# A change to a kernel

A Trainium2 kernel in raw Bass. Each change is traced through the code before it is run; then its result is given, and at the end why.

## The inputs

From the reference program:

~~~python
kernel_name = 'mk_xattn_ffn_d4_seqx_r4_f731e7'
~~~

The reference program's inputs, by name, type and shape:

~~~text
x: float32 [2, 1024, 256]
ctx_1024: float32 [2, 64, 256]
itok_BxS_8_8191: int32 [2, 1024]
itok_BxS2_1_8191: int32 [2, 64]
mask_BxSxS2_if1: int32 [2, 1024, 64]
L0_xattn_w_cq: float32 [256]
L0_xattn_b_cq: float32 []
L0_xattn_w_c: float32 [256]
L0_xattn_b_c: float32 []
L0_xattn_w_q: float32 [256]
L0_xattn_b_q: float32 []
L0_xattn_W_l: float32 [256, 1024]
L0_xattn_b_l: float32 [256]
L0_ffn_wqkv: float32 [2, 256, 1536]
L0_ffn_q_scale: float32 [2, 64]
L0_ffn_k_scale: float32 [2, 64]
L0_ffn_wo: float32 [2, 512, 256]
L0_ffn_ln_g: float32 [2, 256]
L0_ffn_ln_b: float32 [2, 256]
L0_ffn_w1: float32 [2, 256, 1364]
L0_ffn_b1: float32 [2, 1364]
L0_ffn_w2: float32 [2, 682, 256]
L0_ffn_b2: float32 [2, 256]
L1_ffn_w_router: float32 [8, 256]
L1_ffn_w_gate: float32 [512, 256]
L1_ffn_w_down: float32 [8, 256, 512]
L2_xattn_w_q: float32 [256, 256]
L2_xattn_b_q: float32 [256]
L2_xattn_w_k: float32 [256, 256]
L2_xattn_b_k: float32 [256]
L2_xattn_w_v: float32 [256, 256]
L2_xattn_b_v: float32 [256]
L2_xattn_w_o: float32 [256, 256]
L2_xattn_b_o: float32 [256]
L2_ffn_clip_x: float32 [1]
L2_ffn_clip_down: float32 [1]
L2_ffn_w_gate: float32 [704, 256]
L2_ffn_w_up: float32 [704, 256]
L2_ffn_w_down: float32 [256, 704]
L3_xattn_W_q: float32 [256, 256]
L3_xattn_W_k: float32 [256, 256]
L3_xattn_W_v: float32 [256, 256]
L3_xattn_W_o: float32 [256, 256]
L3_ffn_gate_w: float32 [256, 8]
L3_ffn_w1: float32 [8, 256, 512]
L3_ffn_w2: float32 [8, 512, 256]
~~~

## The kernel

This version passes the check below. Parts that the changes do not touch are left out, as marked.

~~~python
from contextlib import ExitStack
import numpy as np
import concourse.bass as bass
from concourse import mybir
ALU = mybir.AluOpType
ACT = mybir.ActivationFunctionType
AX = mybir.AxisListType
F32 = mybir.dt.float32
BF16 = mybir.dt.bfloat16
I32 = mybir.dt.int32
U32 = mybir.dt.uint32
P = 128
BATCH, SEQ, D = 2, 1024, 256
CTX = 64
# ... lines 15 to 18 left out
MASKED = -1e30
# ... lines 20 to 22 left out
        self.sem, self.base, self.per = sem, LIFT, 0
# ... lines 24 to 26 left out
    def at(self, turn, k=1):
        return turn * self.per + (self.base + k)
    def before(self, turn, k=1):
# ... lines 30 to 34 left out
        self.sem = sem
    def begin(self, engine):
        self.engine, self.n = engine, 0
        engine.sem_clear(self.sem)
    def link(self, instruction):
        self.n += 1
        instruction.then_inc(self.sem, 1)
        self.engine.wait_ge(self.sem, self.n)
# ... lines 43 to 56 left out
        self.cT_psum = new("cT_psum")
        self.c_ready = new("c_ready")
        self.cT_ready = new("cT_ready")
        self.prep_psum = new("prep_psum")
        self.c_kept = new("c_kept")
        self.scores_psum = new("scores_psum")
        self.max_ready = new("max_ready")
        self.probs_ready = new("probs_ready")
# ... lines 65 to 75 left out
        self.sums_psum = new("sums_psum")
# ... lines 77 to 108 left out
        self.logits_psum = new("logits_psum")
        self.routed = new("routed")
        self.placed = new("placed")
# ... lines 112 to 122 left out
        self.hidden_psum = new("hidden_psum")
        self.gate_done = new("gate_done")
        self.hidden_ready = new("hidden_ready")
        self.bias_added = new("bias_added")
        self.ones_set = new("ones_set")
# ... lines 128 to 140 left out
def build(nc, dram, out):
    with ExitStack() as ctx:
        def sem(name):
            return ctx.enter_context(nc.semaphore(name))
# ... lines 145 to 193 left out
def begin(per, *signals):
    for n in signals:
        n.each(per)
# ... lines 197 to 291 left out
        self.given, self.loaded, self.all = given, e.dma_sem(f"{stage}_loaded"), 16 * len(given)
# ... lines 293 to 348 left out
def l0_xattn(e, given, x_loaded, ffn):
    nc, s, d, ps = e.nc, e.s, e.dram, e.ps
    with ExitStack() as ctx:
# ... lines 352 to 384 left out
        C_BANK, SCORES, MIX, MIX_T, OUT, PROBS_T = 0, 1, 2, 4, 5, 7
# ... lines 386 to 393 left out
        with nc.Block(no_gpsimd_drain=True) as block:
# ... lines 395 to 408 left out
            def _(pe):
# ... lines 410 to 415 left out
                def transposes(it):
                    pe.wait_ge(s.c_ready.sem, s.c_ready.at(it))
                    pe.wait_ge(s.cT_ready.sem, s.cT_ready.before(it))
# ... lines 419 to 421 left out
                    mm.then_inc(s.cT_psum.sem, 1)
                def scores(it):
                    pe.wait_ge(s.cT_ready.sem, s.cT_ready.at(it))
                    pe.wait_ge(s.probs_ready.sem, s.probs_ready.before(it, 2))
                    pe.matmul(ps[SCORES][:, 0:BATCH * CTX], e.ones[:], q_bias[:], start=True, stop=False, skip_group_check=True)
                    for b in range(BATCH):
                        own = slice(b * CTX, (b + 1) * CTX)
# ... lines 429 to 440 left out
                def mix(it):
                    pe.wait_ge(s.probsT_ready.sem, s.probsT_ready.at(it))
                    pe.wait_ge(s.mix_ready.sem, s.mix_ready.before(it))
                    for b in range(BATCH):
                        own = slice(b * CTX, (b + 1) * CTX)
# ... lines 446 to 455 left out
                def project(it):
                    pe.wait_ge(s.x_done.sem, s.x_done.before(it))
                    for b in range(BATCH):
                        own = slice(b * CTX, (b + 1) * CTX)
# ... lines 460 to 465 left out
                def first(one, two, three):
# ... lines 467 to 469 left out
                    pe.wait_ge(s.ones_set.sem, s.ones_set.at(0))
# ... lines 471 to 493 left out
            def _(act_):
                def copy_c(it):
                    act_.wait_ge(s.cT_psum.sem, s.cT_psum.at(it))
                    act_.wait_ge(s.scores_psum.sem, s.scores_psum.before(it))
                    act_.wait_ge(s.cT_kept.sem, s.cT_kept.before(it))
                    nc.scalar.copy(e.cT[:].rearrange("p b c n -> p (b c n)"), ps[C_BANK]).then_inc(s.cT_ready.sem, 1)
                def exp(it):
                    act_.wait_ge(s.max_ready.sem, s.max_ready.at(it))
                    act_.wait_ge(s.probsT_psum.sem, s.probsT_psum.before(it))
                    for b in range(BATCH):
                        nc.scalar.activation(a[:, b, :], ps[SCORES][:, b * CTX:(b + 1) * CTX], ACT.Exp,
                                             bias=nmax[:, bass.ds(it + b * TILES, 1)],
                                             accum_out=a_sum[:, bass.ds(it + b * TILES, 1)]).then_inc(s.probs_ready.sem, 1)
# ... lines 507 to 536 left out
            def _(v):
                def normal(it):
                    v.wait_ge(s.cT_psum.sem, s.cT_psum.before(it))
# ... lines 540 to 544 left out
                    c.then_inc(s.c_ready.sem, 1)
                def maxima(it):
                    v.wait_ge(s.scores_psum.sem, s.scores_psum.at(it))
                    v.tensor_reduce(nmax[:].rearrange("p (b t) -> p b t", b=BATCH)[:, :, bass.ds(it, 1)],
                                    ps[SCORES][:, 0:BATCH * CTX].rearrange("p (b n) -> p b n", b=BATCH), AX.X, ALU.max, negate=True)\
                     .then_inc(s.max_ready.sem, 1)
                def divide(it):
                    v.wait_ge(s.probs_ready.sem, s.probs_ready.at(it, 2))
                    dve.link(v.reciprocal(a_rec[:].unsqueeze(2), a_sum[:].rearrange("p (b t) -> p b t", b=BATCH)[:, :, it:it + 1]))
                    v.tensor_tensor(a[:], a[:], a_rec[:].unsqueeze(2).broadcast_to((P, BATCH, CTX)), ALU.mult).then_inc(s.scaled.sem, 1)
# ... lines 555 to 568 left out
                def queries():
# ... lines 570 to 575 left out
                    v.wait_ge(s.prep_psum.sem, s.prep_psum.at(0))
# ... lines 577 to 609 left out
            def _(p):
                pool.begin(p)
                p.memset(e.ones[:], 1.0).then_inc(s.ones_set.sem, 1)
                pool.link(p.memset(e.neg_half[:], -0.5))
                group_stats_pool(e, p, 0)
                for it in range(TILES):
                    p.wait_ge(s.c_ready.sem, s.c_ready.at(it))
# ... lines 617 to 619 left out
                    p.wait_ge(s.cT_ready.sem, s.cT_ready.at(it))
# ... lines 621 to 634 left out
        with nc.Block(no_gpsimd_drain=True) as block:
            @block.vector
            def _(v):
                dve.begin(v)
                v.tensor_reduce(top[:], nmax[:].rearrange("p (b t) -> p b t", b=BATCH), AX.X, ALU.min, negate=True)\
                 .then_inc(s.max_ready.sem, 1)
                turned_maximum_dve(e, v, gtop[:], gtop_row[:], BATCH, 2)
                v.tensor_scalar(ngtop[:], ps[2][:, P:P + BATCH], -1.0, None, ALU.mult).then_inc(s.max_ready.sem, 1)
                v.wait_ge(s.sums_psum.sem, s.sums_psum.at(0, 1))
                v.tensor_copy(weighted[:], ps[1][:, 0:D]).then_inc(s.mix_ready.sem, 1)
                dve.link(v.reciprocal(rden[:], ps[0][:, 0:BATCH]))
                v.wait_ge(s.sums_psum.sem, s.sums_psum.at(0, 2))
# ... lines 647 to 653 left out
            def _(act_):
                act_.wait_ge(s.max_ready.sem, s.max_ready.at(0, 2))
# ... lines 656 to 658 left out
                ex.then_inc(s.probs_ready.sem, 1)
# ... lines 660 to 669 left out
            def _(pe):
                pe.wait_ge(s.cT_kept.sem, s.cT_kept.base)
                turned_maximum_pe(e, pe, top[:], gtop_row[:], BATCH, 2)
                pe.wait_ge(s.probs_ready.sem, s.probs_ready.at(0))
# ... lines 674 to 680 left out
                mm.then_inc(s.sums_psum.sem, 1)
                pe.wait_ge(s.mix_ready.sem, s.mix_ready.at(0))
                for ch in range(DCH):
                    for b in range(BATCH):
                        own = slice(b * P // BATCH, (b + 1) * P // BATCH)
                        mm = pe.matmul(ps[3 + b][:, ch:ch + 1], weighted[own, ch * P:(ch + 1) * P], e.ones[own, 0:1],
                                       start=ch == 0, stop=True, skip_group_check=True)
                mm.then_inc(s.sums_psum.sem, 1)
        for n in (s.allreduce, s.maxima_turned, s.maximum_spread, s.probs_ready, s.sums_psum, s.max_ready, s.mix_ready):
            n.close()
HEADS, DH = 8, 64
# ... lines 692 to 703 left out
    for at, first, n in ((0, 0, FULL), (FULL, HID, FULL), (2 * FULL, FULL, LAST), (2 * FULL + GATES_AT, HID + FULL, LAST)):
# ... lines 705 to 714 left out
class AttentionEnd:
# ... lines 716 to 730 left out
    def add(self, v, t):
        e, dve, own = self.e, self.e.chain["dve"], self.e.x[:, t::TILES, :]
# ... lines 733 to 740 left out
        v.tensor_tensor(e.mean_var[:, t::TILES, :], e.mean_var[:, t::TILES, :],
                        e.zero_eps[:].unsqueeze(1).broadcast_to((P, BATCH, 2)), ALU.add).then_inc(self.added.sem, 1)
# ... lines 743 to 748 left out
def l0_ffn(e, ffn):
    nc, s, d, ps = e.nc, e.s, e.dram, e.psum
    dve, act, pool = (e.chain[n] for n in ("dve", "act", "pool"))
    with ExitStack() as ctx:
# ... lines 753 to 800 left out
        before = AttentionEnd(e, ffn)
# ... lines 802 to 838 left out
        with nc.Block(no_gpsimd_drain=True) as block:
# ... lines 840 to 850 left out
            def _(p):
# ... lines 852 to 865 left out
                def widened(m):
                    p.wait_ge(s.rden_ready.sem, s.rden_ready.at(m.turn, m.k))
                    p.wait_ge(s.mixT_psum.sem, s.mixT_psum.at(m.turn, m.k - 1))
                    p.tensor_tensor(rden_wide[:].rearrange("p (h x) -> p h x", x=DH), rden[:, m.b, :].unsqueeze(2).broadcast_to((P, HEADS, DH)),
                                    e.ones[:, 0:1].unsqueeze(2).broadcast_to((P, HEADS, DH)), ALU.mult).then_inc(s.rden_wide.sem, 1)
# ... lines 871 to 914 left out
            def _(pe):
# ... lines 916 to 938 left out
                def scores(m):
                    pe.wait_ge(s.qT_ready.sem, s.qT_ready.at(m.turn, m.k))
                    pe.wait_ge(s.kT_ready.sem, s.kT_ready.at(m.turn, m.k))
                    for g in range(2):
                        if g == 1:
                            pe.wait_ge(s.h2T_ready.sem, s.h2T_ready.at(m.turn, m.k - 1))
                        for half in range(2):
                            for n in range(2):
                                own, j = slice(n * DH, (n + 1) * DH), 2 * g + half
# ... lines 948 to 951 left out
                def probs_transposed(m):
                    for j in range(4):
                        pe.wait_ge(s.probs_ready.sem, s.probs_ready.at(m.turn, 4 * (m.k - 1) + j + 1))
# ... lines 955 to 1081 left out
            def _(a):
# ... lines 1083 to 1114 left out
                def probs(m):
                    for slot in range(HEADS):
# ... lines 1117 to 1120 left out
                        if slot % 2:
                            ex.then_inc(s.probs_ready.sem, 1)
# ... lines 1123 to 1184 left out
            def _(v):
# ... lines 1186 to 1237 left out
                def maxima(m):
# ... lines 1239 to 1242 left out
                    v.wait_ge(s.probs_ready.sem, s.probs_ready.at(m.turn, 4 * (m.k - 2)))
# ... lines 1244 to 1247 left out
                    for j in range(4):
# ... lines 1249 to 1252 left out
                        for half in range(2):
                            slot = 2 * j + half
                            low = v.tensor_tensor_reduce(work[:, m.b, slot, :], ps[:, SCORES + j, half * 2 * P:(half + 1) * 2 * P], mask,
                                                         scale[:, m.b, slot:slot + 1], HUGE, ALU.add, ALU.min, accum_out=bias[:, m.b, slot:slot + 1])
                        low.then_inc(s.bias_ready.sem, 1)
# ... lines 1258 to 1260 left out
                def reciprocals(m):
                    v.wait_ge(s.probs_ready.sem, s.probs_ready.at(m.turn, 4 * m.k))
# ... lines 1263 to 1293 left out
                def gated(m, pair):
# ... lines 1295 to 1297 left out
                    for j in (2 * pair, 2 * pair + 1):
                        col, of = 2 * DCH + j, 2 * (j % 2) * P
                        own = units(j)
# ... lines 1301 to 1393 left out
        end(turns, *four, s.scores_psum, s.probs_ready, s.probsT_psum, s.bias_ready, s.pT_act, s.pT_dve, s.hid_psum, s.gate_ready, s.ff_ready)
# ... lines 1395 to 1403 left out
CHOICES = 2
ITEMS = ALL_TILES * CHOICES
WIDTH = 3
CAPACITY_TILES = -(-CAPACITY // P)
DROPPING_TILES = EXPERTS * CAPACITY_TILES
# ... lines 1409 to 1411 left out
def expert_constants():
    rows = [np.arange(MAX_TILES + 1) * P, np.arange(P) - (P - 1), np.arange(ITEMS) + 1, np.arange(EXPERTS) * CAPACITY_TILES * P]
    at = np.cumsum([0] + [len(r) for r in rows])
    return np.concatenate(rows), [slice(int(a), int(b)) for a, b in zip(at[:-1], at[1:])]
class Moe(Ahead):
    def __init__(self, e, ctx, stage, router, *weights):
# ... lines 1418 to 1420 left out
        self.const = sb("constants", [P, len(expert_constants()[0])])
        self.p_col = sb("p_col", [P, 1])
        self.tri32 = sb("tri32", [P, P])
        self.weights = [sb(n, shape) for n, shape, _ in weights]
        super().__init__(e, stage, [(self.router[:, :, 0:EXPERTS], router), (self.number, "expert_number"), (self.const, "expert_constants"),
                                    (self.p_col, "p_col"), (self.tri32, "tri")] + [(w, of) for w, (_, _, of) in zip(self.weights, weights)])
PAIRS = ALL_TILES // 2
class Plan:
    def __init__(self, e, ctx, stage, n_tiles, row_width):
        sb = memory(e, ctx, stage)
        self.c_all = sb("c_all", [P, ALL_TILES, D])
        self.weights = sb("weights", [P, ITEMS])
        self.token = sb("token", [P, n_tiles], U32)
        self.to_pair = sb("to_pair", [P, n_tiles], U32)
        self.rows = sb("rows", [P, n_tiles, row_width])
        self.expert_of = sb("expert_of", [P, n_tiles], I32)
        self.table = e.nc.dram_tensor(f"{stage}_table", (ALL_TILES * P, row_width), F32).ap()
        self.pairs = e.nc.dram_tensor(f"{stage}_pairs", (P * ITEMS, D), F32).ap()
        self.in_pairs = self.pairs.rearrange("(p i) d -> p i d", i=ITEMS)
        self.table_kept = e.dma_sem(f"{stage}_table_kept")
        self.cleared = e.dma_sem(f"{stage}_cleared")
# ... lines 1442 to 1447 stand in the diff
        sb = memory(e, ctx, stage)
        E8 = EXPERTS
        every = (P, ALL_TILES, E8)
        self.cT = sb("cT", [P, ALL_TILES, DCH, P])
        self.chosen = sb("chosen", every, BF16)
        self.hots = sb("hots", [P, ALL_TILES, CHOICES, E8])
        self.comb = sb("comb", every)
        self.number = sb("expert_number", [P, E8])
        if spare:
            for_rows, for_scan, for_values = spare
            self.in_row = for_rows[:, 0:ITEMS * P].rearrange("p (i n) -> p i n", n=P)
            self.scan = for_scan[:].rearrange("p (n t x) -> p n t x", n=2, x=E8)
            self.values = for_values[:].rearrange("p (c t x) -> p c t x", c=CHOICES, x=E8)
        else:
            self.in_row = sb("in_row", [P, ITEMS, P], BF16)
# ... lines 1463 to 1474 left out
        self.slot = sb("slot", [P, ITEMS])
        self.in_tile = sb("in_tile", [P, ITEMS, n_tiles], BF16)
        self.high = sb("high", [P, ITEMS])
        self.low = sb("low", [P, ITEMS])
        self.place = sb("place", [P, ITEMS, 2, n_tiles], BF16)
        self.of_slot = sb("of_slot", [P, 2, n_tiles])
        self.tile = sb("tile", [P, n_tiles])
        self.empty = sb("empty", [P, n_tiles])
        self.pair_f = sb("pair_f", [P, n_tiles])
        if not self.dropping:
# ... lines 1485 to 1487 left out
            self.past = sb("past", [P, n_tiles, E8])
            self.expert_f = sb("expert_f", [P, n_tiles])
# ... lines 1490 to 1493 left out
    def logits(self, pe, t, place):
        e = self.e
        for ch in range(DCH):
            mm = pe.matmul(e.ps[self.LOGITS][:, place * EXPERTS:place * EXPERTS + P], self.cT[:, t, ch, :], self.given.router[:, ch, :],
                           start=ch == 0, stop=ch == DCH - 1, skip_group_check=True)
        return mm
    def sums(self, pe):
        e, s, n8 = self.e, self.e.s, ALL_TILES * EXPERTS
        pe.wait_ge(s.routed.sem, s.routed.at(0))
        pe.matmul(e.ps[self.SUMS][:, 0:n8], self.tri[:], flat(self.chosen[:]), start=True, stop=True, skip_group_check=True)
        pe.matmul(e.ps[self.SUMS][:, n8:2 * n8], self.ones_bf[:], flat(self.chosen[:]), start=True, stop=True, skip_group_check=True)\
          .then_inc(s.sums_psum.sem, 1)
# ... lines 1506 to 1516 stand in the diff
        of = self.values[:, 0, :, :] if self.dropping else self.pair[:, 1, :]
        e.nc.scalar.activation(of, of, ACT.Exp).then_inc(s.probs_ready.sem, 1)
    def assign(self, v, dve, turn):
        s, ps, given, E8, n8 = self.e.s, self.e.ps, self.given, EXPERTS, ALL_TILES * EXPERTS
        every = (P, ALL_TILES, E8)
        _, (of_p, to_p, of_item, of_base) = expert_constants()
        by_expert = lambda a: a.unsqueeze(2).broadcast_to(every)
        numbers = self.number[:].unsqueeze(1).broadcast_to(every)
        v.wait_ge(s.logits_psum.sem, s.logits_psum.at(0))
# ... lines 1526 to 1528 left out
        if self.dropping:
            dve.link(v.tensor_reduce(self.top[:, 0, :], self.values[:, 0, :, :], AX.X, ALU.max))
            v.tensor_tensor(self.values[:, 0, :, :], self.values[:, 0, :, :], by_expert(self.top[:, 0, :]), ALU.subtract).then_inc(s.max_ready.sem, 1)
            v.wait_ge(s.probs_ready.sem, s.probs_ready.at(turn))
# ... lines 1533 to 1535 left out
        for c in range(CHOICES):
            dve.link(v.tensor_reduce(self.top[:, c, :], self.values[:, c, :, :], AX.X, ALU.max))
            dve.link(v.tensor_tensor(self.equal[:], self.values[:, c, :, :], by_expert(self.top[:, c, :]), ALU.is_equal))
            dve.link(v.tensor_tensor(self.equal[:], self.equal[:], numbers, ALU.mult))
            dve.link(v.tensor_reduce(self.index[:], self.equal[:], AX.X, ALU.min))
            dve.link(v.tensor_tensor(self.hots[:, :, c, :], numbers, by_expert(self.index[:]), ALU.is_equal))
            if c == 0:
                dve.link(v.scalar_tensor_tensor(self.values[:, 1, :, :], self.hots[:, :, 0, :], MASKED, self.values[:, 0, :, :], ALU.mult, ALU.add))
        v.tensor_tensor(self.chosen[:], self.hots[:, :, 0, :], self.hots[:, :, 1, :], ALU.add).then_inc(s.routed.sem, 1)
        if self.dropping:
            v.wait_ge(s.routed.sem, s.routed.at(0))
            dve.link(v.tensor_tensor(self.comb[:], self.values[:, 0, :, :], self.chosen[:], ALU.mult))
        else:
            v.tensor_tensor(self.pair[:, 1, :], self.top[:, 1, :], self.top[:, 0, :], ALU.subtract).then_inc(s.max_ready.sem, 1)
            v.wait_ge(s.probs_ready.sem, s.probs_ready.at(turn))
# ... lines 1551 to 1556 left out
        v.wait_ge(s.sums_psum.sem, s.sums_psum.at(0))
        dve.link(v.tensor_copy(flat(self.scan[:, 0, :, :]), ps[self.SUMS][:, n8:2 * n8]))
        step, at = 1, 0
# ... lines 1560 to 1566 left out
        by_item = lambda a: a.unsqueeze(2).broadcast_to((P, ALL_TILES, CHOICES, E8))
        if self.dropping:
# ... lines 1569 to 1572 left out
            dve.link(v.tensor_tensor(self.comb[:], self.comb[:], self.weight[:].unsqueeze(2).broadcast_to((P, ALL_TILES, E8)), ALU.mult))
            dve.link(v.tensor_tensor(self.scan[:, 0, :, :], self.rank[:], self.const[:, of_base].unsqueeze(1).broadcast_to((P, ALL_TILES, E8)), ALU.add))
            dve.link(v.scalar_tensor_tensor(self.rank[:], self.rank[:], float(CAPACITY), self.scan[:, 0, :, :], ALU.is_le, ALU.mult))
        else:
            dve.link(v.tensor_tensor(self.filled[:], count.unsqueeze(2).broadcast_to((P, E8, ALL_TILES)),
                                     self.const[:, of_p][:, 0:ALL_TILES].unsqueeze(1).broadcast_to((P, E8, ALL_TILES)), ALU.is_gt))
# ... lines 1579 to 1587 left out
            dve.link(v.tensor_tensor(self.rank[:], self.rank[:], self.base[:].unsqueeze(1).broadcast_to((P, ALL_TILES, E8)), ALU.add))
            dve.link(v.tensor_scalar(self.ends[:, 1 - at, :], self.ends[:, at, :], float(P), None, ALU.mult))
            dve.link(v.tensor_tensor(self.past[:], self.const[:, of_p][:, 0:self.n_tiles].unsqueeze(2).broadcast_to((P, self.n_tiles, E8)),
                                     self.ends[:, 1 - at, :].unsqueeze(1).broadcast_to((P, self.n_tiles, E8)), ALU.is_ge))
            dve.link(v.tensor_reduce(self.expert_f[:], self.past[:], AX.X, ALU.add))
            v.tensor_scalar(self.plan.expert_of[:], self.expert_f[:], float(E8 - 1), None, ALU.min)
        dve.link(v.tensor_tensor(self.prod[:], self.hots[:], by_item(self.rank[:]), ALU.mult))
        dve.link(v.tensor_reduce(self.slot[:].rearrange("p (t c) -> p t c", c=CHOICES), self.prod[:], AX.X, ALU.add))
        dve.link(v.tensor_scalar(self.high[:], self.slot[:], 1.0 / P, (P - 1) / 2.0 / P, ALU.mult, ALU.add))
# ... lines 1597 to 1610 stand in the diff
        dve.link(v.tensor_copy(flat(self.of_slot[:]), ps[self.PLACES][:, 0:2 * self.n_tiles]))
        dve.link(v.tensor_scalar(self.tile[:], self.of_slot[:, 1, :], 1.0 / CHOICES, -0.75, ALU.mult, ALU.add))
        dve.link(v.tensor_scalar(self.tile[:], self.tile[:], MAGIC, None, ALU.add))
        dve.link(v.tensor_scalar(self.tile[:], self.tile[:], -MAGIC, 0.0, ALU.add, ALU.max))
        v.scalar_tensor_tensor(self.plan.token[:], self.tile[:], float(P), self.of_slot[:, 0, :], ALU.mult, ALU.add)
        v.tensor_scalar(self.empty[:], self.of_slot[:, 1, :], 0.0, 2.0 * P * ITEMS, ALU.is_equal, ALU.mult)
        dve.link(v.scalar_tensor_tensor(self.pair_f[:], self.of_slot[:, 0, :], float(ITEMS), self.of_slot[:, 1, :], ALU.mult, ALU.add))
        v.scalar_tensor_tensor(self.plan.to_pair[:], self.pair_f[:], -1.0, self.empty[:], ALU.add, ALU.max)
def route(e, ctx, stage, given, plan, n_tiles, spare):
    nc, s, ps = e.nc, e.s, e.ps
    dve = e.chain["dve"]
    routing = Routing(e, ctx, stage, given, plan, n_tiles, False, spare)
    c_all, cT = plan.c_all, routing.cT
# ... lines 1624 to 1631 stand in the diff
            for g in range(PAIRS):
                sp.wait_ge(s.c_ready.sem, s.c_ready.at(0, 2 * g + 2))
                sp.dma_start(table_rows[:, 2 * g:2 * g + 2, :], c_all[:, 2 * g:2 * g + 2, :]).then_inc(plan.table_kept, 16)
# ... lines 1635 to 1644 stand in the diff
                for n in range(2):
                    for ch in range(DCH):
                        at = n * D + ch * P
                        mm = pe.transpose(ps[g % 2][:, at:at + P], c_all[:, 2 * g + n, ch * P:(ch + 1) * P], e.ident[:])
                mm.then_inc(s.cT_psum.sem, 1)
            def logits(g):
                pe.wait_ge(s.cT_ready.sem, s.cT_ready.at(0, g + 1))
                for t in (2 * g, 2 * g + 1):
                    mm = routing.logits(pe, t, t)
# ... lines 1654 to 1658 left out
            logits(PAIRS - 1).then_inc(s.logits_psum.sem, 1)
            routing.sums(pe)
            routing.places(pe)
        @block.scalar
        def _(act_):
            for g in range(PAIRS):
                act_.wait_ge(s.cT_psum.sem, s.cT_psum.at(0, g + 1))
                nc.scalar.copy(cT[:, 2 * g:2 * g + 2, :, :].rearrange("p t c k -> p (t c k)"), ps[g % 2]).then_inc(s.cT_ready.sem, 1)
            routing.exponents(act_, 0)
        @block.vector
        def _(v):
            dve.begin(v)
            v.wait_ge(s.ln_rstd.sem, s.ln_rstd.base)
            for t in range(ALL_TILES):
                v.tensor_scalar(c_all[:, t, :], e.x[:, t, :], e.mean_var[:, t, 0:1], e.rstd[:, t:t + 1], ALU.subtract, ALU.mult)\
                 .then_inc(s.c_ready.sem, 1)
            v.wait_ge(given.loaded, given.all)
            routing.constants(v, dve)
            routing.assign(v, dve, 0)
    end(1, s.c_ready, s.cT_psum, s.cT_ready, s.ones_set, s.logits_psum, s.probs_ready, s.routed, s.sums_psum, s.placed, s.prep_psum, s.max_ready)
def by_pair(buf):
    return buf.rearrange("p (b t) d -> p t b d", b=BATCH)
class PlainAttention:
    C_T, SCORES, MIX, PROBS_T = 0, 1, 2, 4
# ... lines 1683 to 1694 left out
    def begin(self):
        s = self.e.s
        begin(1, s.norm_ready, s.yT_psum, s.hT_ready, s.scores_psum, s.max_ready, s.probs_ready, s.probsT_psum, s.probsT_ready, s.mix_psum,
              s.ln_var, s.ln_rstd, s.mask_ready, s.bias_ready)
# ... lines 1699 to 1711 left out
    def scores(self, pe, n):
        e, s, both = self.e, self.e.s, BATCH * CTX
        pe.wait_ge(s.hT_ready.sem, s.hT_ready.at(n))
        pe.wait_ge(s.probs_ready.sem, s.probs_ready.at(n - 1))
        if n == 0:
            pe.wait_ge(s.mask_ready.sem, s.mask_ready.at(0))
            for b in range(BATCH):
                own = slice(b * both + b * CTX, b * both + (b + 1) * CTX)
# ... lines 1720 to 1725 left out
    def probs_transposed(self, pe, n):
        e, s = self.e, self.e.s
        pe.wait_ge(s.probs_ready.sem, s.probs_ready.at(n))
        pe.wait_ge(s.probsT_ready.sem, s.probsT_ready.at(n - 1))
        pe.transpose(e.ps[self.PROBS_T][:, 0:P], self.a[:, n % 2, :, :].rearrange("p b c -> p (b c)"), e.ident[:]).then_inc(s.probsT_psum.sem, 1)
    def mix(self, pe, n):
# ... lines 1732 to 1734 left out
        for b in range(BATCH):
            own = slice(b * CTX, (b + 1) * CTX)
# ... lines 1737 to 1750 left out
    def exp(self, act_, n):
        e, s = self.e, self.e.s
        act_.wait_ge(s.max_ready.sem, s.max_ready.at(n))
# ... lines 1754 to 1759 left out
        ex.then_inc(s.probs_ready.sem, 1)
# ... lines 1761 to 1771 left out
    def maxima(self, v, n):
        e, s = self.e, self.e.s
        v.wait_ge(s.scores_psum.sem, s.scores_psum.at(n))
        v.wait_ge(s.probs_ready.sem, s.probs_ready.at(n - 2))
        wide = (BATCH + 1) * CTX
        v.tensor_reduce(self.nmax[:, n % 2, :], e.ps[self.SCORES][:, 0:BATCH * wide].rearrange("p (b c) -> p b c", b=BATCH)[:, :, 0:CTX],
                        AX.X, ALU.max, negate=True).then_inc(s.max_ready.sem, 1)
    def reciprocals(self, v, dve, n):
        s = self.e.s
        v.wait_ge(s.probs_ready.sem, s.probs_ready.at(n))
# ... lines 1782 to 1796 left out
    def rstd(self, p, pool, n):
# ... lines 1798 to 1801 left out
        p.tensor_tensor(by_pair(e.rstd[:].unsqueeze(2))[:, n, :, 0], var, e.neg_half[:, 0:BATCH], ALU.pow).then_inc(s.ln_rstd.sem, 1)
def attend_and_route(e, ctx, given, plan, *following):
# ... lines 1804 to 1806 left out
    routing = Routing(e, ctx, "l1_route", given, plan, DROPPING_TILES, True)
    routing.LOGITS = 6
    c_all, cT, rows = plan.c_all, routing.cT, plan.rows
    attention = PlainAttention(e, ctx, c_all, cT)
    C_T = 5
    HIDDEN = (7, attention.C_T, attention.SCORES, attention.MIX, C_T)
    EARLY = {6: 0, 8: 1, 9: 2, 10: 3, 12: 4}
    UP_TO_SUMS = 7
# ... lines 1815 to 1822 stand in the diff
            sp.wait_ge(e.loaded, attention.causal_loaded)
            load(e, sp, *given.given[:-1])
# ... lines 1825 to 1831 stand in the diff
                  .then_inc(plan.cleared, 16)
            for g in range(PAIRS):
                sp.wait_ge(s.hidden_ready.sem, s.hidden_ready.at(2 * g + 1))
                sp.dma_start(table_rows[:, g, :, :], by_pair(rows[:, 0:ALL_TILES, :])[:, g, :, :]).then_inc(plan.table_kept, 16)
        @block.gpsimd
        def _(p):
            pool.begin(p)
            p.memset(given.router[:, :, EXPERTS:], 0.0)
# ... lines 1840 to 1845 stand in the diff
                pe.wait_ge(s.c_ready.sem, s.c_ready.at(n))
                pe.wait_ge(s.cT_ready.sem, s.cT_ready.at(n - 1))
                for b in range(BATCH):
                    for ch in range(DCH):
                        at = b * D + ch * P
                        mm = pe.transpose(ps[C_T][:, at:at + P], c_all[:, n + b * TILES, ch * P:(ch + 1) * P], e.ident[:])
                mm.then_inc(s.cT_psum.sem, 1)
            def logits(n):
# ... lines 1854 to 1860 stand in the diff
            def hidden(h):
                if h >= len(HIDDEN):
                    pe.wait_ge(s.hidden_ready.sem, s.hidden_ready.at(h - len(HIDDEN)))
                elif h == 1:
                    pe.wait_ge(s.hT_ready.sem, s.hT_ready.at(TILES - 1))
                elif h == 2:
                    pe.wait_ge(s.probs_ready.sem, s.probs_ready.at(TILES - 1))
                elif h == 3:
                    pe.wait_ge(s.ln_var.sem, s.ln_var.at(TILES - 1))
                elif h == 4:
                    pe.wait_ge(s.cT_ready.sem, s.cT_ready.at(TILES - 1))
                for ch in range(DCH):
                    mm = pe.matmul(ps[HIDDEN[h % len(HIDDEN)]], cT[:, tile_at(h), ch, :], w_gate[:, ch, :], start=ch == 0, stop=ch == DCH - 1)
                mm.then_inc(s.hidden_psum.sem, 1)
            for n in range(TILES + 5):
# ... lines 1876 to 1885 left out
                if n == TILES + 4:
                    of_logits.then_inc(s.logits_psum.sem, 1)
# ... lines 1888 to 1893 left out
            routing.sums(pe)
            for h in range(UP_TO_SUMS, ALL_TILES):
                hidden(h)
            routing.places(pe)
        @block.scalar
        def _(act_):
            def copy_cT(n):
                act_.wait_ge(s.cT_psum.sem, s.cT_psum.at(n))
                nc.scalar.copy(by_pair(cT[:].rearrange("p t c k -> p t (c k)"))[:, n, :, :], ps[C_T].rearrange("p (b d) -> p b d", b=BATCH))\
                  .then_inc(s.cT_ready.sem, 1)
# ... lines 1904 to 1916 left out
            for h in range(ALL_TILES):
                act_.wait_ge(s.hidden_psum.sem, s.hidden_psum.at(h))
                nc.scalar.activation(rows[:, tile_at(h), :], ps[HIDDEN[h % len(HIDDEN)]], ACT.Silu).then_inc(s.hidden_ready.sem, 1)
        @block.vector
        def _(v):
            def normal(n):
# ... lines 1923 to 1926 left out
                c.then_inc(s.c_ready.sem, 1)
# ... lines 1928 to 1948 left out
QCH = -(-QI // P)
# ... lines 1950 to 1954 left out
GU_PIECES = 4
# ... lines 1956 to 1973 left out
class Quantiser:
# ... lines 1975 to 1983 left out
    def begin(self):
        s = self.e.s
        begin(1, s.probs_ready, s.ones_set, s.inv_ready, s.scaled, s.clipped, s.prep_ready, s.prep_psum, s.up_w_ready)
# ... lines 1987 to 1990 left out
    def of_piece(self, k, gu, d):
        if k < GU_PIECES:
            own = slice(k * 2 * QCH // GU_PIECES, (k + 1) * 2 * QCH // GU_PIECES)
            return gu[:, own, :]
        return d[:, k - GU_PIECES:k - GU_PIECES + 1, :]
    def constants(self, p):
        p.memset(self.ffn.less_magic[:], -MAGIC)
        p.memset(self.ffn.magic[:], MAGIC).then_inc(self.e.s.ones_set.sem, 1)
    def scales(self, v, dve):
# ... lines 2000 to 2013 left out
        v.wait_ge(s.probs_ready.sem, s.probs_ready.at(0))
# ... lines 2015 to 2017 left out
    def sigmoid(self, act_):
        e, s = self.e, self.e.s
        act_.wait_ge(self.raw.loaded, self.raw.all)
        e.nc.scalar.activation(self.ffn.sig[:], self.raw.clips[:], ACT.Exp, scale=-1.0).then_inc(s.probs_ready.sem, 1)
    def scale(self, act_, k):
        e, s, raw = self.e, self.e.s, self.raw
        if k == 0:
            act_.wait_ge(s.inv_ready.sem, s.inv_ready.at(0))
            act_.wait_ge(s.ones_set.sem, s.ones_set.at(0))
# ... lines 2027 to 2041 left out
    def turn(self, pe, k):
# ... lines 2043 to 2058 left out
        mm.then_inc(s.prep_psum.sem, 1)
    def take(self, v, k):
        e, s, ps, ffn = self.e, self.e.s, self.e.ps, self.ffn
        v.wait_ge(s.prep_psum.sem, s.prep_psum.at(k))
# ... lines 2063 to 2072 left out
def shared_hidden_experts(e, ctx, stage, plan, given, quantiser, diag):
    nc, s, ps = e.nc, e.s, e.ps
    n_tiles, rows, pairs, w_down = DROPPING_TILES, plan.rows, plan.pairs, given.weights[1]
    hT = memory(e, ctx, stage)("hT", [P, 2, MCH, P])
    gathered = [e.dma_sem(f"{stage}_gathered{t}") for t in range(n_tiles)]
# ... lines 2078 to 2080 left out
    DIAGONAL_AT, OF_ONE = (0, 1, 2, 3, 18, 19, 20, 21), ITEMS // 8
# ... lines 2082 to 2084 left out
    with nc.Block(no_gpsimd_drain=True) as block:
        @block.gpsimd
        def _(p):
# ... lines 2088 to 2095 left out
            for t in range(n_tiles):
# ... lines 2097 to 2099 left out
                p.indirect_dma_start(pairs, bass.IndirectOffsetOnAxis(ap=plan.to_pair[:, t:t + 1], axis=0), rows[:, t, 0:D], None,
                                     bounds_check=P * ITEMS - 1, oob_is_err=False).then_inc(scattered, 16)
            p.wait_ge(scattered, 16 * n_tiles)
# ... lines 2103 to 2125 left out
        def _(v):
            dve.begin(v)
            quantiser.scales(v, dve)
            for t in range(n_tiles):
# ... lines 2130 to 2136 left out
                if t in DIAGONAL_AT:
                    at = DIAGONAL_AT.index(t) * OF_ONE
                    own = slice(at, at + OF_ONE)
# ... lines 2140 to 2156 left out
def own_experts(e, ctx, stage, plan, n_tiles, up_weight, down_weight):
# ... lines 2158 to 2174 left out
    with nc.Block(no_gpsimd_drain=True) as block:
        @block.gpsimd
        def _(p):
# ... lines 2178 to 2193 left out
            for t in range(n_tiles):
# ... lines 2195 to 2197 left out
                p.indirect_dma_start(pairs, bass.IndirectOffsetOnAxis(ap=to_pair[:, t:t + 1], axis=0), y[:, j, :], None,
                                     bounds_check=P * ITEMS - 1, oob_is_err=False).then_inc(scattered[j], 16)
# ... lines 2200 to 2390 left out
PARTS = 3
XH, XD = 16, 16
class Xattn(Ahead):
    def __init__(self, e, ctx, name, biased, before=None):
# ... lines 2395 to 2399 left out
        given = [(self.own_head, "own_head")] + [(w, name + n) for w, n in zip(self.matrices, names)]
# ... lines 2401 to 2406 left out
        else:
# ... lines 2408 to 2413 left out
            own = self.c_all[:, 4:, :]
# ... lines 2415 to 2458 left out
    def load_rows(self, sp):
        sp.wait_ge(self.e.s.ones_set.sem, self.e.s.ones_set.at(0))
        sp.wait_ge(self.parts_stored, 3 * 16)
        for at in (0, P // 2):
            for j in range(PARTS):
                own = slice(at + PARTS * j, at + PARTS * (j + 1))
                sp.dma_start(self.query_rows[own].rearrange("i t p -> i (t p)"), self.of_query.rearrange("i t p -> i (t p)")).then_inc(self.rows_loaded, 16)
                sp.dma_start(self.key_rows[own].rearrange("i b h n -> i (b h n)"),
                             self.of_slope[j:j + 1].rearrange("i r n -> i (r n)").broadcast_to((PARTS, BATCH * XH * CTX))).then_inc(self.rows_loaded, 16)
            own = slice(at + PARTS * PARTS, at + PARTS * PARTS + PARTS)
            sp.dma_start(self.key_rows[own].rearrange("i b h n -> i (b h n)"), self.of_key.rearrange("i r n -> i (r n)")).then_inc(self.rows_loaded, 16)
    def products(self, pe):
        e, s, ps = self.e, self.e.s, self.e.ps
        pe.wait_ge(self.loaded, self.all)
        for half in range(2):
# ... lines 2474 to 2476 left out
        mm.then_inc(s.prep_psum.sem, 1)
# ... lines 2478 to 2481 left out
        mm.then_inc(s.prep_psum.sem, 1)
# ... lines 2483 to 2486 left out
    def take_keys(self, v):
        s, dve = self.e.s, self.e.chain["dve"]
        v.wait_ge(s.prep_psum.sem, s.prep_psum.at(0, 1))
# ... lines 2490 to 2495 left out
    def spread_keys(self, v, half):
        s, wide = self.e.s, (P, XH // 4, CTX)
# ... lines 2498 to 2503 left out
    def take_values(self, v, b):
        s = self.e.s
        v.wait_ge(self.e.chain["dve"].sem, self.cleared)
        v.wait_ge(s.prep_psum.sem, s.prep_psum.at(0, 2))
# ... lines 2508 to 2524 left out
def cross_attention(e, name, biased, sink, given, *following, rows=None):
    nc, s, ps = e.nc, e.s, e.ps
    dve, pool = e.chain["dve"], e.chain["pool"]
    with ExitStack() as ctx:
# ... lines 2529 to 2561 left out
        CQ, MO, SCORES, PROBS_T = 0, 1, 2, 6
# ... lines 2563 to 2565 left out
        with nc.Block(no_gpsimd_drain=True) as block:
# ... lines 2567 to 2570 left out
            def _(pe):
                if biased:
                    given.products(pe)
                def transposed(m):
                    pe.wait_ge(s.c_ready.sem, s.c_ready.at(m.it, m.k))
                    pe.wait_ge(s.cT_ready.sem, s.cT_ready.at(m.it, m.k - 1))
# ... lines 2577 to 2579 left out
                    mm.then_inc(s.cT_psum.sem, 1)
                def queries(m):
                    pe.wait_ge(s.cT_ready.sem, s.cT_ready.at(m.it, m.k))
# ... lines 2583 to 2587 left out
                def scores(m):
                    if m.n == 0:
                        pe.wait_ge(s.kT_ready.sem, s.kT_ready.at(0) if biased else s.kT_ready.base)
                        if not biased:
                            pe.wait_ge(given.rows_loaded, 2 * (2 * PARTS + 1) * 16)
                    pe.wait_ge(s.q_ready.sem, s.q_ready.at(m.it, m.k))
                    pe.wait_ge(s.max_ready.sem, s.max_ready.before(m.it, m.k))
# ... lines 2595 to 2640 left out
            def _(act_):
                def normal(m):
# ... lines 2643 to 2645 left out
                    act_.wait_ge(s.cT_psum.sem, s.cT_psum.before(m.it, m.k))
                    nc.scalar.activation(e.cs[:, m.b, :], e.x[:, k, :], ACT.Identity, scale=e.rstd[:, k:k + 1], bias=less_mean[:, k:k + 1])\
                      .then_inc(s.c_ready.sem, 1)
                def copy_c(m):
                    act_.wait_ge(s.cT_psum.sem, s.cT_psum.at(m.it, m.k))
                    act_.wait_ge(s.q_psum.sem, s.q_psum.before(m.it, m.k))
                    nc.scalar.copy(flat(e.cT[:, m.b, :, :]), ps[CQ][:, 0:D]).then_inc(s.cT_ready.sem, 1)
# ... lines 2653 to 2660 left out
                def exp(m):
                    act_.wait_ge(s.max_ready.sem, s.max_ready.at(m.it, m.k))
                    nc.scalar.activation(flat(probs[:, m.b, :, :]), flat(probs[:, m.b, :, :]), ACT.Exp, scale=float(XD) ** -0.5)\
                      .then_inc(s.probs_ready.sem, 1)
# ... lines 2665 to 2688 left out
            def _(v):
# ... lines 2690 to 2703 left out
                def subtract(m):
# ... lines 2705 to 2707 left out
                    v.tensor_tensor(probs[:, m.b, :, :], of, top[:, m.b, :].unsqueeze(2).broadcast_to((P, XH, CTX)), ALU.subtract)\
                     .then_inc(s.max_ready.sem, 1)
                def denominators(m):
                    v.wait_ge(s.probs_ready.sem, s.probs_ready.at(m.it, m.k))
# ... lines 2712 to 2743 left out
            def _(p):
                pool.begin(p)
                def add_bias(m):
                    k = m.it + m.b * TILES
                    p.wait_ge(s.c_ready.sem, s.c_ready.at(m.it, m.k))
# ... lines 2749 to 2777 left out
def l2_ffn(e, ffn, following, rows):
# ... lines 2779 to 2781 left out
    with ExitStack() as ctx:
# ... lines 2783 to 2798 left out
        with nc.Block(no_gpsimd_drain=True) as block:
# ... lines 2800 to 2806 left out
            def _(v):
                dve.begin(v)
                v.wait_ge(s.h_max.sem, s.h_max.base)
                v.tensor_reduce(one[:], rows.amax[:], AX.X, ALU.max).then_inc(s.max_ready.sem, 1)
# ... lines 2811 to 2837 left out
        with nc.Block(no_gpsimd_drain=True) as block:
# ... lines 2839 to 2842 left out
            def _(pe):
                def transposes(m):
                    pe.wait_ge(s.c_ready.sem, s.c_ready.at(m.turn, m.k))
                    pe.wait_ge(s.cT_ready.sem, s.cT_ready.before(m.turn, m.k))
# ... lines 2847 to 2850 left out
                    mm.then_inc(s.cT_psum.sem, 1)
                def hidden(m):
                    pe.wait_ge(s.cT_ready.sem, s.cT_ready.at(m.turn, m.k))
                    for j in range(QCH):
                        pe.wait_ge(s.hidden_ready.sem, s.hidden_ready.at(m.turn, QCH * (m.k - 2) + j + 1))
# ... lines 2856 to 2859 left out
                        mm.then_inc(s.hidden_psum.sem, 1)
# ... lines 2861 to 2868 left out
            def _(act_):
                def copy(m):
                    act_.wait_ge(s.cT_psum.sem, s.cT_psum.at(m.turn, m.k))
                    act_.wait_ge(s.hidden_psum.sem, s.hidden_psum.before(m.turn, QCH * m.k))
                    nc.scalar.copy(xqT[:, m.slot, :, :, :].rearrange("p b c n -> p (b c n)"), ps[m.slot]).then_inc(s.cT_ready.sem, 1)
                def gates(m):
                    for j in range(QCH):
                        act_.wait_ge(s.hidden_psum.sem, s.hidden_psum.at(m.turn, QCH * (m.k - 1) + j + 1))
                        act_.wait_ge(s.hidden_ready.sem, s.hidden_ready.at(m.turn, QCH * (m.k - 2) + j + 1))
# ... lines 2878 to 3078 left out
def rotary():
    one = np.float32
    half = np.arange(0, DH, 2, dtype=one)
# ... lines 3082 to 3090 left out
def laid_out(inp):
# ... lines 3092 to 3120 left out
    own, before, none = np.where(k <= q, 0, MASKED), np.where(k >= q, 0, MASKED), np.full((P, P), MASKED)
# ... lines 3122 to 3164 left out
~~~

## The check

Each version is built for the chip and then run in the instruction-level simulator with its race detector on. The run must end, and the outputs must be finite and agree with the reference within bounds. A version can fail by a data race, a semaphore race, a deadlock, NaN or inf, wrong values, a read of memory that it has not written, or a refusal by the build. The simulator fills memory that was never written with NaN and refuses most reads of bytes that still belong to an earlier tile. The race detector takes semaphore waits and drains, with what follows from them, as order. Queue order serves between TensorE's matmuls and transposes, except in the row-tile case below; on another engine it does not order a compute instruction's write after an earlier compute instruction's read, whatever the distance. It also counts as data races, when nothing orders them, two engines on one PSUM bank and 32-partition quadrant, reads included; two matmuls from different row tiles of one tiling mode into one bank and quadrant; and two Pool instructions in which different Q7 cores both read or both write the same 16 partitions, the cores being counted from each operand's start partition. A wait on an engine's compute instruction covers its earlier compute instructions. Most reads of SBUF or PSUM bytes last written under another tensor's name are refused, padding included.

## Change 1, to the kernel above

~~~diff
--- before.py
+++ after.py
@@ -1442,6 +1442,7 @@
 class Routing:
     LOGITS = 2
     SUMS, PLACES = 3, 4
+    PARTS = 4
     def __init__(self, e, ctx, stage, given, plan, n_tiles, dropping, spare=None):
         self.e, self.given, self.plan, self.n_tiles, self.dropping = e, given, plan, n_tiles, dropping
         self.const = given.const
@@ -1506,11 +1507,18 @@
     def places(self, pe):
         e, s = self.e, self.e.s
         for i in range(ITEMS):
-            if i % (ITEMS // 2) == 0:
-                pe.wait_ge(s.placed.sem, s.placed.at(0, i // (ITEMS // 2) + 1))
+            if i == 0:
+                pe.wait_ge(s.ones_set.sem, s.ones_set.at(0, 2))
+            if i % (ITEMS // self.PARTS) == 0:
+                pe.wait_ge(s.placed.sem, s.placed.at(0, max(i // (ITEMS // self.PARTS), 1) + 2))
             mm = pe.matmul(e.ps[self.PLACES][:, 0:2 * self.n_tiles], self.in_row[:, i, :], self.place[:, i, :, :].rearrange("p c n -> p (c n)"),
                            start=i == 0, stop=i == ITEMS - 1)
         mm.then_inc(s.prep_psum.sem, 1)
+    def item_numbers(self, p):
+        s, of_item = self.e.s, expert_constants()[1][2]
+        p.wait_ge(s.placed.sem, s.placed.at(0, 1))
+        p.tensor_tensor(self.place[:, :, 1, :], self.in_tile[:], self.const[:, of_item].unsqueeze(2).broadcast_to((P, ITEMS, self.n_tiles)), ALU.mult)\
+         .then_inc(s.ones_set.sem, 1)
     def exponents(self, act_, turn):
         e, s = self.e, self.e.s
         act_.wait_ge(s.max_ready.sem, s.max_ready.at(turn))
@@ -1597,14 +1605,17 @@
         dve.link(v.tensor_scalar(self.high[:], self.high[:], MAGIC, None, ALU.add))
         dve.link(v.tensor_scalar(self.high[:], self.high[:], -MAGIC, float(P), ALU.add, ALU.mult))
         v.scalar_tensor_tensor(self.low[:], self.high[:], -1.0, self.slot[:], ALU.mult, ALU.add)
-        dve.link(v.tensor_tensor(self.in_tile[:], self.high[:].unsqueeze(2).broadcast_to((P, ITEMS, self.n_tiles)),
-                                 self.const[:, of_p][:, 1:self.n_tiles + 1].unsqueeze(1).broadcast_to((P, ITEMS, self.n_tiles)), ALU.is_equal))
-        v.tensor_scalar(self.place[:, :, 0, :], self.in_tile[:], given.p_col[:], None, ALU.mult)
-        v.tensor_tensor(self.place[:, :, 1, :], self.in_tile[:], self.const[:, of_item].unsqueeze(2).broadcast_to((P, ITEMS, self.n_tiles)), ALU.mult)
-        for half in range(2):
-            own = slice(half * ITEMS // 2, (half + 1) * ITEMS // 2)
-            v.tensor_tensor(self.in_row[:, own, :], self.low[:, own].unsqueeze(2).broadcast_to((P, ITEMS // 2, P)),
-                            self.const[:, to_p].unsqueeze(1).broadcast_to((P, ITEMS // 2, P)), ALU.is_equal).then_inc(s.placed.sem, 1)
+        v.tensor_tensor(self.in_tile[:], self.high[:].unsqueeze(2).broadcast_to((P, ITEMS, self.n_tiles)),
+                        self.const[:, of_p][:, 1:self.n_tiles + 1].unsqueeze(1).broadcast_to((P, ITEMS, self.n_tiles)), ALU.is_equal)\
+         .then_inc(s.placed.sem, 1)
+        wide = ITEMS // self.PARTS
+        for part in range(self.PARTS):
+            own = slice(part * wide, (part + 1) * wide)
+            if part == 1:
+                v.wait_ge(s.placed.sem, s.placed.at(0, 1))
+                v.tensor_scalar(self.place[:, :, 0, :], self.in_tile[:], given.p_col[:], None, ALU.mult)
+            v.tensor_tensor(self.in_row[:, own, :], self.low[:, own].unsqueeze(2).broadcast_to((P, wide, P)),
+                            self.const[:, to_p].unsqueeze(1).broadcast_to((P, wide, P)), ALU.is_equal).then_inc(s.placed.sem, 1)
         dve.link(v.tensor_tensor(self.prod[:], self.hots[:], by_item(self.comb[:]), ALU.mult))
         v.tensor_reduce(self.plan.weights[:].rearrange("p (t c) -> p t c", c=CHOICES), self.prod[:], AX.X, ALU.add)
         v.wait_ge(s.prep_psum.sem, s.prep_psum.at(0))
@@ -1624,8 +1635,9 @@
     table_rows = plan.table.rearrange("(t p) d -> p t d", p=P)
     begin(ALL_TILES, s.c_ready)
     begin(PAIRS, s.cT_psum, s.cT_ready)
-    begin(1, s.ones_set, s.logits_psum, s.max_ready, s.probs_ready, s.routed, s.sums_psum, s.prep_psum)
-    begin(2, s.placed)
+    begin(1, s.logits_psum, s.max_ready, s.probs_ready, s.routed, s.sums_psum, s.prep_psum)
+    begin(1 + routing.PARTS, s.placed)
+    begin(2, s.ones_set)
     with nc.Block(no_gpsimd_drain=True) as block:
         @block.sync
         def _(sp):
@@ -1635,10 +1647,11 @@
         @block.gpsimd
         def _(p):
             p.memset(given.router[:, :, EXPERTS:], 0.0).then_inc(s.ones_set.sem, 1)
+            routing.item_numbers(p)
         @block.tensor
         def _(pe):
             pe.wait_ge(given.loaded, given.all)
-            pe.wait_ge(s.ones_set.sem, s.ones_set.at(0))
+            pe.wait_ge(s.ones_set.sem, s.ones_set.at(0, 1))
             def transposes(g):
                 pe.wait_ge(s.c_ready.sem, s.c_ready.at(0, 2 * g + 2))
                 pe.wait_ge(s.cT_ready.sem, s.cT_ready.at(0, g - 1))
@@ -1815,8 +1828,9 @@
     tile_at = lambda h: h // BATCH + h % BATCH * TILES
     table_rows = by_pair(plan.table.rearrange("(t p) d -> p t d", p=P))
     attention.begin()
-    begin(1, s.c_ready, s.cT_psum, s.cT_ready, s.hidden_psum, s.hidden_ready, s.ones_set, s.logits_psum, s.routed, s.sums_psum, s.prep_psum)
-    begin(2, s.placed)
+    begin(1, s.c_ready, s.cT_psum, s.cT_ready, s.hidden_psum, s.hidden_ready, s.logits_psum, s.routed, s.sums_psum, s.prep_psum)
+    begin(1 + routing.PARTS, s.placed)
+    begin(2, s.ones_set)
     with nc.Block(no_gpsimd_drain=True) as block:
         @block.sync
         def _(sp):
@@ -1825,7 +1839,7 @@
             down, of_down = given.given[-1]
             sp.dma_start(down[:], e.dram[of_down]).then_inc(given.loaded, 16)
             load_ahead(e, sp, *following)
-            sp.wait_ge(s.ones_set.sem, s.ones_set.at(0))
+            sp.wait_ge(s.ones_set.sem, s.ones_set.at(0, 1))
             for g in range(GROUPS):
                 sp.dma_start(plan.in_pairs[:, g * ITEMS // GROUPS:(g + 1) * ITEMS // GROUPS, :],
                              rows[:, ALL_TILES:ALL_TILES + ITEMS // (2 * GROUPS), :].rearrange("p t (a d) -> p (t a) d", d=D))\
@@ -1840,6 +1854,7 @@
             p.memset(rows[:, ALL_TILES:ALL_TILES + ITEMS // (2 * GROUPS), :], 0.0).then_inc(s.ones_set.sem, 1)
             for n in range(TILES):
                 attention.rstd(p, pool, n)
+            routing.item_numbers(p)
         @block.tensor
         def _(pe):
             def transposes(n):
@@ -1854,7 +1869,7 @@
                 pe.wait_ge(s.cT_ready.sem, s.cT_ready.at(n))
                 if n == 0:
                     pe.wait_ge(e.loaded, e.loads)
-                    pe.wait_ge(s.ones_set.sem, s.ones_set.at(0))
+                    pe.wait_ge(s.ones_set.sem, s.ones_set.at(0, 1))
                 for b in range(BATCH):
                     mm = routing.logits(pe, n + b * TILES, n * BATCH + b)
                 return mm
~~~

### Trace

1. The hunks, in order.
 - `Routing` gains `PARTS = 4`, a class attribute.
 - `places` makes PE wait on `ones_set` (value 2), then on `placed` at four points. `item_numbers`, new, runs on Pool: it waits `placed` 1, writes `place[:, :, 1, :]` from `in_tile` and `const`, and increments `ones_set`.
 - `assign` drops the `dve.link` on `in_tile` and gives that instruction a `placed` increment. It splits `in_row` into four parts, and moves the `place[:, :, 0, :]` write behind part 0 and a wait on `placed` 1.
 - `route`: `placed` gets 5 per turn and `ones_set` gets 2. Pool calls `item_numbers`, and PE's first wait becomes `ones_set.at(0, 1)`.
 - `attend_and_route`: the same counts, Pool's call after `rstd`, and `at(0, 1)` in the SP and PE waits.

2. The name `PARTS`. A module-level `PARTS = 3` stands later for `Xattn`. The changed code reads only `self.PARTS` and `routing.PARTS`, which find the class attribute 4. There is no clash.

3. The `placed` count. With BATCH 2, SEQ 1024 and P 128 there are 16 tiles, so ITEMS is 32 and `wide` is 8. Increments: `in_tile` gives 1, and parts 0, 1, 2, 3 give 2, 3, 4, 5. The total of 5 equals `1 + routing.PARTS`. All five come from the Vector engine, in its order.

4. PE's waits. At i=0, `max(0, 1) + 2` is 3. At i=8 it is `1 + 2 = 3`, at i=16 it is 4, and at i=24 it is 5. Matmuls 0 to 7 need part 0 (value 2) and `place[..., 0, :]`, which precedes part 1 on the Vector queue, so value 3 covers both. Matmuls 8 to 15 need part 1 (3), 16 to 23 need part 2 (4), and 24 to 31 need part 3 (5). Each wait matches its data.

5. The `place` item half. It is now written by Pool, and `pe.wait_ge(s.ones_set.sem, s.ones_set.at(0, 2))` at i=0 precedes every matmul that reads it. Pool and Vector write different middle indices of `place`, hence disjoint bytes. The operands are all SBUF, so Pool's lack of PSUM access does not matter; a two-input multiply is an ordinary Pool operation, and every operand starts at partition 0, so each Q7 core keeps its own 16 partitions.

6. Could Pool read `const` before it lands? Pool has no wait on `given.loaded`. In `route`, Vector does `v.wait_ge(given.loaded, given.all)` before `assign`, and Pool waits on an increment of a later Vector instruction, so the order follows. In `attend_and_route` the corresponding Vector lines are left out; `assign` itself reads `const` there too.

7. Can `ones_set` value 1 be met by the wrong increment? Both increments are Pool's. The second needs `placed` 1, which needs `logits_psum`, and PE does not get to logits before passing `ones_set.at(0, 1)`: in `route` this is the second PE wait, in `attend_and_route` the n == 0 wait. The memset therefore completes first. No cycle arises either: Pool waits on `in_tile`, which waits on neither Pool's second increment nor `places`.

8. Does the final Vector wait deadlock? `v.wait_ge(s.prep_psum.sem, s.prep_psum.at(0))` needs the last matmul, which needs `placed` 5 and `ones_set` 2. Vector issues all four parts before that wait, with only `placed.at(0, 1)` in between, met by its own earlier instruction. It proceeds.

9. Neighbours of the removed link. The old order was: link on `high`; `v.scalar_tensor_tensor(self.low[:], self.high[:], -1.0, self.slot[:], ...)` without a wait; then `dve.link(v.tensor_tensor(self.in_tile[:], ...))`. The link's wait on `in_tile` also covered the earlier `low` write, so every later read of `in_tile` and `low` was ordered.

10. The new order: `low` is written with no increment; `in_tile` is written with `.then_inc(s.placed.sem, 1)` and no wait after it; the loop starts with part = 0. `if part == 1:` is false, so `v.wait_ge(s.placed.sem, s.placed.at(0, 1))` is not executed. The next instruction reads `self.low[:, 0:8]` and writes `in_row[:, 0:8, :]`.

11. Is there any wait between the `low` write and that read? The link on `high` comes before `low`, so it cannot cover it. The `in_tile` increment is only a signal; nothing on Vector waits for it yet. For part 1 the wait on value 1 stands in front, and covers `low` as an earlier instruction; parts 2 and 3 follow that same wait. Only part 0 is exposed, 8 fp32 columns on 128 partitions.

12. Does Vector's queue order close it? The Trainium skill's Vector engine page states that the drain after each operation is not a data-visibility fence, and that a same-engine read after a write needs a semaphore; it also measured that one intervening Vector operation removed the stale read. Here `in_tile` does intervene, so the values might well be right. But the check counts only semaphore waits and drains as order outside TensorE, and there is none here. The write of `low` and the read of its first 8 columns stay unordered.

13. `in_tile` itself: the read into `place[..., 0, :]` comes after the part 1 wait, and Pool's read after its own wait on `placed` 1. Both are ordered. The later `prod` write stands where it did, and the `placed` wait before it is a stronger one than none.

14. Weighing. Counts, PE waits, Pool's new instruction and its inputs hold. What remains is part 0 reading `low` after the loss of the link's wait, in `route` as well as `attend_and_route`, and on every schedule, since the missing order is in the program. The value would probably be right, so a data race report is expected ahead of wrong values. The remaining doubt is whether the detector accepts a read two Vector instructions after the write.

Verdict before the run: it fails with a data race (chance of passing: 15 in 100).

### Result

The version failed with a data race.

~~~text
RaceCondition: Single-core race (core 0)
READ(l1_route_low) without proper synchronization with prior op WRITE(l1_route_low) which is DVE instruction #1904, but this READ is only synchronized with DVE instructions through #1903.
Prior Instruction I-7881 : DVE TensorScalarPtr wait:S[dve_order]>=77 out=[dt.float32@l1_route_low_set:[[32, 128], [1, 32]]] in=[dt.float32@l1_route_high_set:[[32, 128], [1, 32]], -1, dt.float32@l1_route_slot_set:[[32, 128], [1, 32]]] op0=AluOpType.mult reverse0=False op1=AluOpType.add reverse1=False apply_transpose=False is_tensor_scalar_addr=False is_scalar_tensor_tensor=True is_tensor_tensor_scan=False negate_second_output=False 
Current Instruction I-7883 : DVE TensorTensor out=[dt.bfloat16@l1_route_in_row_set:[[4096, 128], [1, 1024]]] in=[dt.float32@l1_route_low_set:[[32, 128], [1, 8], [0, 128]], dt.float32@l1_ffn_in_constants_set+40:[[208, 128], [0, 8], [1, 128]]] op=AluOpType.is_equal  update:S[placed]++1
~~~

## Trying a fix

Steps 10 and 11 found this. I-7881 is the `low` write, Vector instruction #1904; I-7883 is part 0 of `in_row`, reading 8 columns, synchronized only through #1903. The wait on `placed` 1 must precede part 0; `route` shares `assign`, so one move mends both.

~~~diff
--- before.py
+++ after.py
@@ -1609,9 +1609,9 @@
                         self.const[:, of_p][:, 1:self.n_tiles + 1].unsqueeze(1).broadcast_to((P, ITEMS, self.n_tiles)), ALU.is_equal)\
          .then_inc(s.placed.sem, 1)
+        v.wait_ge(s.placed.sem, s.placed.at(0, 1))
         wide = ITEMS // self.PARTS
         for part in range(self.PARTS):
             own = slice(part * wide, (part + 1) * wide)
             if part == 1:
-                v.wait_ge(s.placed.sem, s.placed.at(0, 1))
                 v.tensor_scalar(self.place[:, :, 0, :], self.in_tile[:], given.p_col[:], None, ALU.mult)
             v.tensor_tensor(self.in_row[:, own, :], self.low[:, own].unsqueeze(2).broadcast_to((P, wide, P)),
~~~

The wait on `in_tile`'s increment now stands before all four parts and covers the earlier `low` write. The `place[:, :, 0, :]` write stays behind it, and Pool still starts from the same increment. No increment moves, so `placed` still ends at 5 and `ones_set` at 2; Vector waits only on an instruction already issued. A second fault could hide in left-out lines or in Pool's new instruction, but the printed orders hold, so a pass is expected. Chance of passing: 88 in 100.

The patched version passed the check.

The run confirms that the wait in front of part 0 removes the reported race and that the counts still hold under the check; the patched version was not run on a chip. It cures the fault, since `low` is complete before part 0 reads it. It takes back only the placing of part 0 ahead of the wait; the four parts and Pool's instruction stay. The sentence that the wait on `placed` 1 must precede part 0 was too strict: a `dve.link` on the `low` write would order that read too, though it was not run.

## Why change 1 failed

The deciding rule is the check's own: only waits and drains order Vector instructions, and an increment alone is a signal. Before the change, the link on `in_tile` protected these lines, because its wait covered the earlier `low` write too.

Harm on a chip is unclear: the skill's measurement that one intervening Vector instruction removes the stale read was made in other cases.

The trace in hindsight. The forecast before the first run was right, and by the true cause, found in steps 10 to 12. Step 1 is false where it says that in `route` "PE's first wait becomes `ones_set.at(0, 1)`": the first PE wait there is `given.loaded`, and `ones_set` is the second, as step 7 has it. Step 6 rested partly on left-out lines of `attend_and_route`. The result settles the doubt in step 14: the detector refuses a read two Vector instructions after the write. The patched version's pass, with the same counts and the same Pool instruction, bears out steps 3 to 8 under the check.

To carry over. When a link on a Vector instruction becomes a bare increment with its wait placed further on, list the earlier reads and writes that the old wait covered, and check every instruction that now stands before the new wait, the first loop trip included.
